# Block-wise pipelining of the layer-1 attention applications, with layer-0 head sums shared between GpSimd and VectorE

A Trainium2 kernel in raw Bass, reviewed for correctness before it was run.

## The reference

~~~python
import numpy as np
import jax
import jax.numpy as jnp
def _softmax(x, axis=-1):
    return jax.nn.softmax(x, axis=axis)
def _gelu(x):
    return jax.nn.gelu(x, approximate=True)
def _silu(x):
    return jax.nn.silu(x)
def _sigmoid(x):
    return jax.nn.sigmoid(x)
def _layernorm(x, axis=-1, eps=1e-05):
    m = jnp.mean(x, axis=axis, keepdims=True)
    v = jnp.var(x, axis=axis, keepdims=True)
    return (x - m) / jnp.sqrt(v + eps)
def _scatter_add(tgt, idx, src, axis=0):
    return tgt.at[idx].add(src)
def _segment_sum(src, seg, n):
    return jax.ops.segment_sum(src, seg, n)
kernel_name = 'mk_adj_preln_d4_adj_r2_131708'
def setup_inputs(seed: int=0):
    np.random.seed(seed)
    _w = jnp.asarray
    def _rec_inputs():
        import jax
        import jax.numpy as jnp
        _gk = jax.random.key(seed)
        x = -0.003407 + 1.001 * jax.random.normal(jax.random.fold_in(_gk, 1), (2048, 64), jnp.float32)
        _a = jax.random.bernoulli(jax.random.fold_in(_gk, 2), 0.0078125, (2048, 2048))
        adj = _a.astype(jnp.int32)
        return (x, adj)
    x, adj = _rec_inputs()
    def _L0_gnn_setup():
        import jax, jax.numpy as jnp
        import numpy as np
        N = 1024
        ATOM_D = 64
        H = 8
        NB = 8
        D = ATOM_D * H
        NEG_SLOPE = 0.2
        key = jax.random.key(seed)
        ks = jax.random.split(key, 12)
        inp = {'atom_embeddings': jax.random.normal(ks[0], (N, ATOM_D), dtype=jnp.float32), 'edges': jax.random.randint(ks[1], (N, N), -1, NB, dtype=jnp.int32), 'Qw': jax.random.normal(ks[2], (ATOM_D, D), dtype=jnp.float32) / np.sqrt(ATOM_D), 'Qb': jnp.zeros((D,), dtype=jnp.float32), 'Kw': jax.random.normal(ks[3], (ATOM_D, D), dtype=jnp.float32) / np.sqrt(ATOM_D), 'Kb': jnp.zeros((D,), dtype=jnp.float32), 'Vw': jax.random.normal(ks[4], (ATOM_D, D), dtype=jnp.float32) / np.sqrt(ATOM_D), 'Vb': jnp.zeros((D,), dtype=jnp.float32), 'a': jax.random.normal(ks[5], (NB, 2 * D, H), dtype=jnp.float32) * np.sqrt(2.0 / (2 * D + H)) * 1.414, 'Pw': jax.random.normal(ks[6], (D, ATOM_D), dtype=jnp.float32) / np.sqrt(D), 'Pb': jnp.zeros((ATOM_D,), dtype=jnp.float32)}
        return inp
    _L0_gnn_all = _L0_gnn_setup()
    _L0_gnn_in = {k: v for k, v in _L0_gnn_all.items() if k in ('Qw', 'Qb', 'Kw', 'Kb', 'Vw', 'Vb', 'a', 'Pw', 'Pb')}
    del _L0_gnn_all
    def _L1_gnn_setup():
        import jax, jax.numpy as jnp
        import numpy as np
        N = 2048
        OUT = 64
        EMB = 8
        K_TAYLOR = 4
        EPS = 1e-12
        key = jax.random.key(seed)
        k1, k2, k3, k4 = jax.random.split(key, 4)
        h = jax.random.normal(k1, (N, OUT), dtype=jnp.float32)
        adj = jax.random.randint(k2, (N, N), 0, 2, dtype=jnp.int32)
        w_k = jax.random.normal(k3, (OUT, EMB), dtype=jnp.float32)
        w_q = jax.random.normal(k4, (OUT, EMB), dtype=jnp.float32)
        return {'h': h, 'adj': adj, 'w_k': w_k, 'w_q': w_q}
    _L1_gnn_all = _L1_gnn_setup()
    _L1_gnn_in = {k: v for k, v in _L1_gnn_all.items() if k in ('w_k', 'w_q')}
    del _L1_gnn_all
    def _L2_gnn_setup():
        import jax, jax.numpy as jnp
        import numpy as np
        ALPHA = 0.2
        NEG_INF = -9000000000000000.0
        key = jax.random.key(seed)
        k1, k2, k3, k4 = jax.random.split(key, 4)
        N, F_IN, F_OUT = (512, 64, 64)
        h = jax.random.normal(k1, (N, F_IN), dtype=jnp.float32)
        adj = jax.random.randint(k2, (N, N), 0, 2, dtype=jnp.int32)
        lim_W = 1.414 * np.sqrt(6.0 / (F_IN + F_OUT))
        W = jax.random.uniform(k3, (F_IN, F_OUT), minval=-lim_W, maxval=lim_W, dtype=jnp.float32)
        lim_a = 1.414 * np.sqrt(6.0 / (2 * F_OUT + 1))
        a = jax.random.uniform(k4, (2 * F_OUT, 1), minval=-lim_a, maxval=lim_a, dtype=jnp.float32)
        return {'h': h, 'adj': adj, 'W': W, 'a': a}
    _L2_gnn_all = _L2_gnn_setup()
    _L2_gnn_in = {k: v for k, v in _L2_gnn_all.items() if k in ('W', 'a')}
    del _L2_gnn_all
    def _L3_gnn_setup():
        import jax, jax.numpy as jnp
        import numpy as np
        EPS = 1e-07
        def _mobius_add(x, y):
            x2 = jnp.sum(x * x, axis=-1, keepdims=True)
            y2 = jnp.sum(y * y, axis=-1, keepdims=True)
            xy = jnp.sum(x * y, axis=-1, keepdims=True)
            num = (1.0 + 2.0 * xy + y2) * x + (1.0 - x2) * y
            den = 1.0 + 2.0 * xy + x2 * y2
            return num / jnp.maximum(den, EPS)
        def _lambda_x(x):
            return 2.0 / jnp.clip(1.0 - jnp.sum(x * x, axis=-1, keepdims=True), EPS, None)
        def _logmap(y, x):
            u = _mobius_add(-x, y)
            un = jnp.clip(jnp.linalg.norm(u, axis=-1, keepdims=True), EPS, 1.0 - 1e-05)
            return 2.0 / _lambda_x(x) * jnp.arctanh(un) * (u / un)
        def _expmap(v, x):
            vn = jnp.clip(jnp.linalg.norm(v, axis=-1, keepdims=True), EPS, None)
            second = jnp.tanh(_lambda_x(x) * vn * 0.5) * (v / vn)
            return _mobius_add(x, second)
        key = jax.random.key(seed)
        k1, k2 = jax.random.split(key)
        N, D = (512, 64)
        u = jax.random.normal(k1, (N, D), dtype=jnp.float32)
        x = 0.5 * u / (1.0 + jnp.linalg.norm(u, axis=-1, keepdims=True))
        adj = jax.random.randint(k2, (N, N), 0, 2, dtype=jnp.int32)
        return {'x': x, 'adj': adj}
    _L3_gnn_all = _L3_gnn_setup()
    _L3_gnn_in = {k: v for k, v in _L3_gnn_all.items() if k in ()}
    del _L3_gnn_all
    return {'x': x, 'adj': adj, 'L0_gnn_Qw': _L0_gnn_in['Qw'], 'L0_gnn_Qb': _L0_gnn_in['Qb'], 'L0_gnn_Kw': _L0_gnn_in['Kw'], 'L0_gnn_Kb': _L0_gnn_in['Kb'], 'L0_gnn_Vw': _L0_gnn_in['Vw'], 'L0_gnn_Vb': _L0_gnn_in['Vb'], 'L0_gnn_a': _L0_gnn_in['a'], 'L0_gnn_Pw': _L0_gnn_in['Pw'], 'L0_gnn_Pb': _L0_gnn_in['Pb'], 'L1_gnn_w_k': _L1_gnn_in['w_k'], 'L1_gnn_w_q': _L1_gnn_in['w_q'], 'L2_gnn_W': _L2_gnn_in['W'], 'L2_gnn_a': _L2_gnn_in['a']}
def reference(x, adj, L0_gnn_Qw, L0_gnn_Qb, L0_gnn_Kw, L0_gnn_Kb, L0_gnn_Vw, L0_gnn_Vb, L0_gnn_a, L0_gnn_Pw, L0_gnn_Pb, L1_gnn_w_k, L1_gnn_w_q, L2_gnn_W, L2_gnn_a):
    import jax
    import jax.numpy as jnp
    def _L0_gnn_ref(atom_embeddings, edges, Qw, Qb, Kw, Kb, Vw, Vb, a, Pw, Pb):
        import jax, jax.numpy as jnp
        import numpy as np
        N = 1024
        ATOM_D = 64
        H = 8
        NB = 8
        D = ATOM_D * H
        NEG_SLOPE = 0.2
        n, d = atom_embeddings.shape
        nb, two_d, h = a.shape
        D_ = two_d // 2
        Q = atom_embeddings @ Qw + Qb
        K = atom_embeddings @ Kw + Kb
        V = atom_embeddings @ Vw + Vb
        A1 = a[:, :D_, :]
        A2 = a[:, D_:, :]
        S1 = jnp.einsum('id,kdh->ikh', Q, A1)
        S2 = jnp.einsum('jd,kdh->jkh', K, A2)
        kidx = jnp.clip(edges, 0, nb - 1)
        rows = jnp.arange(n)
        e = S1[rows[:, None], kidx] + S2[rows[None, :], kidx]
        valid = (edges >= 0)[..., None]
        e = jnp.where(valid, jax.nn.leaky_relu(e, negative_slope=NEG_SLOPE), 0.0)
        attn = jax.nn.softmax(e, axis=1)
        Vh = V.reshape(n, h, d)
        out = jnp.einsum('ijh,jhd->ihd', attn, Vh).reshape(n, h * d)
        return out @ Pw + Pb
    def _L1_gnn_ref(h, adj, w_k, w_q):
        import jax, jax.numpy as jnp
        import numpy as np
        N = 2048
        OUT = 64
        EMB = 8
        K_TAYLOR = 4
        EPS = 1e-12
        h = h - h.mean(axis=-1, keepdims=True)
        h = h / jnp.maximum(jnp.linalg.norm(h, axis=-1, keepdims=True), EPS)
        k = h @ w_k
        q = h @ w_q
        scores = k @ q.T / jnp.sqrt(jnp.float32(EMB))
        a_att = jax.nn.softmax(scores, axis=-1)
        a = adj.astype(jnp.float32) * a_att
        a = a / a.sum(axis=-1, keepdims=True)
        result = a
        fact = 1.0
        for i in range(2, K_TAYLOR):
            a = a @ a
            fact = fact * i
            result = result + a / fact
        return result @ h
    def _L2_gnn_ref(h, adj, W, a):
        import jax, jax.numpy as jnp
        import numpy as np
        ALPHA = 0.2
        NEG_INF = -9000000000000000.0
        F_OUT = W.shape[1]
        Wh = h @ W
        a1, a2 = (a[:F_OUT, 0], a[F_OUT:, 0])
        e = (Wh @ a1)[:, None] + (Wh @ a2)[None, :]
        e = jax.nn.leaky_relu(e, negative_slope=ALPHA)
        scores = jnp.where(adj > 0, e, jnp.float32(NEG_INF))
        attention = jax.nn.softmax(scores, axis=1)
        h_prime = attention @ Wh
        return jax.nn.elu(h_prime)
    def _L3_gnn_ref(x, adj):
        import jax, jax.numpy as jnp
        import numpy as np
        EPS = 1e-07
        def _mobius_add(x, y):
            x2 = jnp.sum(x * x, axis=-1, keepdims=True)
            y2 = jnp.sum(y * y, axis=-1, keepdims=True)
            xy = jnp.sum(x * y, axis=-1, keepdims=True)
            num = (1.0 + 2.0 * xy + y2) * x + (1.0 - x2) * y
            den = 1.0 + 2.0 * xy + x2 * y2
            return num / jnp.maximum(den, EPS)
        def _lambda_x(x):
            return 2.0 / jnp.clip(1.0 - jnp.sum(x * x, axis=-1, keepdims=True), EPS, None)
        def _logmap(y, x):
            u = _mobius_add(-x, y)
            un = jnp.clip(jnp.linalg.norm(u, axis=-1, keepdims=True), EPS, 1.0 - 1e-05)
            return 2.0 / _lambda_x(x) * jnp.arctanh(un) * (u / un)
        def _expmap(v, x):
            vn = jnp.clip(jnp.linalg.norm(v, axis=-1, keepdims=True), EPS, None)
            second = jnp.tanh(_lambda_x(x) * vn * 0.5) * (v / vn)
            return _mobius_add(x, second)
        mask = adj > 0
        logs = jax.vmap(lambda xi: _logmap(x, xi))(x)
        v = jnp.sum(jnp.where(mask[..., None], logs, 0.0), axis=1)
        return _expmap(v, x)
    h = jnp.maximum(_layernorm(x, axis=-1), 0.0)
    x = x + _L0_gnn_ref(h, adj, L0_gnn_Qw, L0_gnn_Qb, L0_gnn_Kw, L0_gnn_Kb, L0_gnn_Vw, L0_gnn_Vb, L0_gnn_a, L0_gnn_Pw, L0_gnn_Pb)
    h = jnp.maximum(_layernorm(x, axis=-1), 0.0)
    x = x + _L1_gnn_ref(h, adj, L1_gnn_w_k, L1_gnn_w_q)
    h = jnp.maximum(_layernorm(x, axis=-1), 0.0)
    x = x + _L2_gnn_ref(h, adj, L2_gnn_W, L2_gnn_a)
    h = jnp.maximum(_layernorm(x, axis=-1), 0.0)
    x = x + _L3_gnn_ref(h, adj)
    return x
_drawn_inputs = setup_inputs
def setup_inputs(seed=0):
    import zlib
    import numpy as np
    out = dict(_drawn_inputs(seed))
    spreads = {'L0_gnn_Qb': (0.0, 2.0),
     'L0_gnn_Kb': (0.0, 2.0),
     'L0_gnn_Vb': (0.0, 0.1),
     'L0_gnn_Pb': (0.0, 0.1)}
    factors = {'L0_gnn_Qw': 3.097}
    for name, (base, spread) in spreads.items():
        noise = np.random.default_rng([zlib.crc32(name.encode()), seed]).standard_normal(out[name].shape)
        drawn = base * np.exp(spread * noise) if base else spread * noise
        out[name] = jnp.asarray(drawn.astype(out[name].dtype))
    for name, factor in factors.items():
        out[name] = (out[name] * factor).astype(out[name].dtype)
    return out
~~~

## The kernel before

This version passed the check below.

Parts that the change does not touch are left out, as marked.

~~~python
import math
from contextlib import ExitStack
import concourse.bass as bass
from concourse import mybir
P = 128
ALU = mybir.AluOpType
ACT = mybir.ActivationFunctionType
AX = mybir.AxisListType
F32 = mybir.dt.float32
BF16 = mybir.dt.bfloat16
U8 = mybir.dt.uint8
I32 = mybir.dt.int32
LN_EPS = 1e-5
NORM_EPS = 1e-12
BALL_EPS = 1e-7
SLOPE = 0.2
MASKED = -9e15
def gnn_stack(nc, x_d, adj_d, Qw, Qb, Kw, Kb, Vw, Vb, a_rel, Pw, Pb, w_k, w_q, W2, a2, out_d):
    N, D = x_d.shape
    NT = N // P
    H = a_rel.shape[2]
    DM = Qw.shape[1]
    DC = DM // P
    REL = 2
    E = w_k.shape[1]
    HALF = 512
    TW = 2 * HALF
    NB = N // TW
    PARTS = 3
    DA = D + 1
    DX = D + 2
    RING = 16
    BLOCKS = N // HALF
    PER_HEAD = BLOCKS * NT
    PAIR = 2 * PER_HEAD
    SLOTS = 4
    NQ = 2 * REL * H
    ctx = ExitStack()
    with ctx:
        def sb(name, shape, dt=F32):
            return ctx.enter_context(nc.sbuf_tensor(name, shape, dt))
# ... lines 42 to 45 left out
        hT = sb("hT", [P, N])
        work = sb("work", [P, NT, D])
        ident = sb("ident", [P, P])
        identb = sb("identb", [P, P], BF16)
# ... lines 50 to 71 left out
        used0 = at[0]
        per_head = ring.rearrange("p r n -> p (r n)").rearrange("p (t h d) -> p t h d", t=NT, h=H)
        assert used0 <= NT * N
        at[0] = 0
# ... lines 76 to 88 left out
        NADJ = RING * HALF * 2 // N
        eT = big[:, :].rearrange("p (t n) -> p t n", t=NT)
        Q_PART, K_PART = (0, 1, 0, 2, 0, 1), (0, 0, 1, 0, 2, 1)
        ER = len(Q_PART) * E
        qT, kT = op_l[:, 0, :], op_r[:, 0, :]
        y = sb("y_nat", [P, NT, D])
        wflat = work[:, :, :].rearrange("p t d -> p (t d)")
        KQ = NT * 2 * E
        kq, kq_rem = wflat[:, 0:KQ], wflat[:, KQ:2 * KQ]
        kq_part = wflat[:, 2 * KQ:2 * KQ + 3 * KQ // 2].bitcast(BF16).rearrange("p (c n) -> p c n", c=PARTS)
        kq_slot = y[:, :, :].rearrange("p t d -> p (t d)")[:, 0:NT * ER].bitcast(BF16)\
            .rearrange("p (w t e) -> p w t e", w=2, t=NT)
        yT = hT
        at[0] = 0
        lhs3 = part(N)
        rden = part(N)
        rdis = part(N)
        NW = 8
        wA = part(NW * HALF).rearrange("p (r n) -> p r n", r=NW)
        wB = part(NW * HALF).rearrange("p (r n) -> p r n", r=NW)
        wC = part(NW * HALF).rearrange("p (r n) -> p r n", r=NW)
        wD = part(NW * HALF).rearrange("p (r n) -> p r n", r=NW)
        assert at[0] <= NT * N
        at[0] = 3 * N
        g3 = part(2 * NT * DX).rearrange("p (v t d) -> p v t d", v=2, t=NT)
        at[0] = 3 * N
        z = part(NT * DX).rearrange("p (t d) -> p t d", t=NT)
        w3 = part(NT * D).rearrange("p (t d) -> p t d", t=NT)
        ps = ctx.enter_context(nc.psum_tensor("ps", [P, 8, HALF], F32))
        psb = ps[:, :, :].rearrange("p b n -> p (b n)").bitcast(BF16).rearrange("p (b n) -> p b n", b=8)
        split_d = nc.dram_tensor("split_scratch", [NQ, PARTS, N], BF16, kind="Internal").ap()
        split2_d = nc.dram_tensor("split2_scratch", [4, PARTS, N], BF16, kind="Internal").ap()
        m_d = nc.dram_tensor("max_scratch", [H, N], F32, kind="Internal").ap()
        m2_d = nc.dram_tensor("max2_scratch", [1, N], F32, kind="Internal").ap()
        vp_d = nc.dram_tensor("value_scratch", [H, P, NT * DA], F32, kind="Internal").ap()
        names = """x_in w_in a_in l12_in rows_in staged0 staged1 valued0 valued1 rows_out split_out m_out vp_out
# ... lines 125 to 128 left out
            scores scores_seen selected relus leaked shifted weights products acc_free
            out_turned out_taken half_sums quarter_sums head_sums x_ready norm_sq norm_rt kq_done kq_ready kqn_done kqn_read big_ready
            kq_t big_b big_s big_bias e_scores e_exp e_masked e_products y_read y_turned y_ready y_products
            ops2 wh_done wh_ready s2_done x2 den dis den_c dis_c logs ratio ratioc un l1 l2 art scl scl_e wgt wm3 turned3 mirrored sums
            z_read z_turned z_ready v_sq v_rt th_in th sec_done g_ready g_turned g_read""".split()
        s = {n: ctx.enter_context(nc.semaphore(n)) for n in names}
        adj_in = [ctx.enter_context(nc.semaphore(f"adj_in{n}")) for n in range(NADJ)]
        staged = [s["staged0"], s["staged1"]]
        valued = [s["valued0"], s["valued1"]]
        STAGED = 16 * (4 * 2 + 1)
        def bc(v, n=D):
            return v.unsqueeze(2).to_broadcast([P, NT, n])
        def row_group(op, b, g, r0, n):
            return op[32 * g + r0:32 * g + r0 + n, b, :]
        block = ctx.enter_context(nc.Block())
        @block.sync
        def _(sp):
            def stage(b, sq, s2q, m_row):
                sp.dma_start(mrow[:, b, :], m_row.to_broadcast([P, N])).then_inc(staged[b], 16)
                for g in range(4):
                    sp.dma_start(row_group(op_l, b, g, 0, PARTS), s2q(g // 2)).then_inc(staged[b], 16)
# ... lines 150 to 159 left out
            sp.dma_start(pw[:, :, :], Pw.rearrange("(c p) n -> p c n", p=P)).then_inc(s["a_in"], 16)
            sp.dma_start(pb[:, :], Pb.rearrange("(o n) -> o n", o=1).to_broadcast([P, D])).then_inc(s["l12_in"], 16)
            sp.dma_start(wkq[:, 0:E], w_k).then_inc(s["l12_in"], 16)
            sp.dma_start(wkq[:, E:2 * E], w_q).then_inc(s["l12_in"], 16)
# ... lines 164 to 190 left out
            with sp.Fori(1, H // 2) as i:
                for b in range(2):
                    sp.wait_ge(s["acc_free"], i * (2 * BLOCKS) + (b - 1) * BLOCKS)
                    stage_head(b, i * 2 + b)
                    stage_values(b, vp_d[bass.ds(i * 2 + b, 1), :, :].rearrange("o p n -> (o p) n"))
# ... lines 196 to 202 left out
            sp.wait_ge(s["m_out"], 32)
            sp.dma_start(mrow[:, 0, :], m2_d[0:1, :].to_broadcast([P, N])).then_inc(s["ops2"], 16)
            sp.wait_ge(s["rows_out"], 16 * (NQ * PARTS * NT // P + 2))
            sp.wait_ge(s["ones"], 5)
            for g in range(4):
                sp.dma_start(row_group(op_l, 0, g, 0, PARTS), split2_d[2 + g // 2, :, :]).then_inc(s["ops2"], 16)
                sp.dma_start(row_group(op_r, 0, g, PARTS, PARTS), split2_d[g // 2, :, :]).then_inc(s["ops2"], 16)
            sp.wait_ge(s["x_ready"], 4)
            sp.dma_start(out_d.rearrange("(t p) d -> p t d", p=P), x[:, :, :]).then_inc(s["out_done"], 16)
            sp.wait_ge(s["out_done"], 16)
        TILES0 = H * PER_HEAD
        ADJ_FIRST = 3
        PROLOGUE = ([("adj", t) for t in range(ADJ_FIRST)] + [("hT", 0)]
                    + [("value", 0), ("value", 1), ("adj", 3), ("value", 2), ("value", 3), ("adj", 4), ("value", 4),
                       ("adj", 5), ("max", 0), ("value", 5), ("max", 1), ("value", 6), ("max", 2), ("value", 7)]
                    + [x for t in range(6, NT) for x in ([("value", t + 2)] if t + 2 < NT else []) + [("adj", t)]])
        TILES3 = [(jt, c) for jt in range(NT) for c in range(jt // (HALF // P), BLOCKS)[::-1 if jt else 1]]
        n3 = len(TILES3)
        MIRROR = [c > jt // (HALF // P) for jt, c in TILES3]
        MIRRORS = [sum(MIRROR[:k + 1]) for k in range(n3)]
        LAG_T, LAG_M, LAG_S = 4, 5, 6
        LAG_W, LAG_P = 5, 7
        @block.gpsimd
        def _(pool):
            for t in range(NADJ):
                pool.dma_start(adjb[:, t, :], adj_d[t * P:(t + 1) * P, :]).then_inc(adj_in[t], 16)
            pool.memset(ident[:, :], 0.0).then_inc(s["ids"], 1)
            pool.memset(identb[:, :], 0.0).then_inc(s["ids"], 1)
            pool.wait_ge(s["ids"], 2)
            for m in (ident, identb):
                pool.affine_select(out=m[:, :], in_=m[:, :], compare_op=ALU.not_equal, fill=1.0, base=0,
                                   pattern=[[-1, P]], channel_multiplier=1).then_inc(s["ids2"], 1)
            pool.memset(op_l[:, :, :], 1.0).then_inc(s["ones"], 1)
            pool.memset(op_r[:, :, :], 1.0).then_inc(s["ones"], 1)
            pool.memset(onesf[:, :], 1.0).then_inc(s["ones"], 1)
            for t in range(NADJ, NT):
                pool.wait_ge(s["adj_turned"], 2 * (t - NADJ + 1))
                pool.dma_start(adjb[:, t % NADJ, :], adj_d[t * P:(t + 1) * P, :])\
                    .then_inc(adj_in[t % NADJ], 16)
            def shift(k, kk, b):
                i0 = kk // NT % BLOCKS * HALF
                pool.wait_ge(s["leaked"], k + 1)
                pool.tensor_tensor(ring[:, kk % RING, :], ring[:, kk % RING, :], mrow[:, b, i0:i0 + HALF],
                                   ALU.subtract).then_inc(s["shifted"], 1)
            with pool.Fori(0, H // 2) as i:
                for kk in range(PAIR):
                    shift(i * PAIR + kk, kk, kk // PER_HEAD)
            for t in range(NT):
                v = per_head[:, t, :, :]
                pool.wait_ge(s["out_taken"], t + 1)
                pool.tensor_tensor(v[:, 0:4, :], v[:, 0:4, :], v[:, 4:8, :], ALU.add).then_inc(s["half_sums"], 1)
                pool.wait_ge(s["half_sums"], t + 1)
                pool.tensor_tensor(v[:, 0:2, :], v[:, 0:2, :], v[:, 2:4, :], ALU.add).then_inc(s["quarter_sums"], 1)
                pool.wait_ge(s["quarter_sums"], t + 1)
                pool.tensor_tensor(y[:, t, :], v[:, 0, :], v[:, 1, :], ALU.add).then_inc(s["head_sums"], 1)
            pool.wait_ge(s["big_bias"], 1)
            pool.wait_ge(s["e_products"], NB * NT)
            pool.memset(op_l[:, :, :], 1.0).then_inc(s["ones"], 1)
            pool.memset(op_r[:, :, :], 1.0).then_inc(s["ones"], 1)
            for kk in range(PER_HEAD):
                shift(TILES0 + kk, kk, 0)
            for k in range(n3 + 1):
                if k < n3:
                    u = k % NW
                    pool.wait_ge(s["logs"], 2 * k + 2)
                    pool.tensor_tensor(wB[:, u, :], wB[:, u, :], wA[:, u, :], ALU.subtract).then_inc(s["ratio"], 1)
                if k >= 1:
                    u = (k - 1) % NW
                    pool.wait_ge(s["l2"], k)
                    pool.tensor_tensor(wD[:, u, :], wD[:, u, :], wC[:, u, :], ALU.subtract).then_inc(s["art"], 1)
        @block.vector
        def _(dve):
# ... lines 275 to 279 left out
            def ts(out, in_, s1, s2, o0, o1=None):
                if o1 is None:
                    return dve.tensor_scalar(out, in_, s1, None, o0)
                return dve.tensor_scalar(out, in_, s1, s2, o0, o1)
# ... lines 284 to 286 left out
            def root(dst, var):
                ts(stat[:, 4, :], var, 1.0, None, ALU.mult).then_inc(s["ln_var"], 1)
                roots[0] += 1
                dve.wait_ge(s["ln_std"], roots[0])
                link(dve.reciprocal(stat[:, 6, :], stat[:, 5, :]))
                link(tt(stat[:, 6, :], stat[:, 6, :], var, ALU.mult))
                link(tt(stat[:, 6, :], stat[:, 6, :], stat[:, 5, :], ALU.add))
                link(ts(stat[:, 6, :], stat[:, 6, :], 0.5, None, ALU.mult))
                link(dve.reciprocal(dst, stat[:, 6, :]))
            def center(v):
                link(dve.reduce_sum(stat[:, 0, :], v, AX.X))
                link(ts(stat[:, 0, :], stat[:, 0, :], 1.0 / D, None, ALU.mult))
                link(tt(work[:, :, :], v, bc(stat[:, 0, :]), ALU.subtract))
            def sum_squares(dst, v, scratch):
                link(tt(scratch, v, v, ALU.mult))
                link(dve.reduce_sum(dst, scratch, AX.X))
            def layer_norm(last=True):
                center(x[:, :, :])
                sum_squares(stat[:, 1, :], work[:, :, :], h[:, :, 0:D])
                link(ts(stat[:, 1, :], stat[:, 1, :], 1.0 / D, LN_EPS, ALU.mult, ALU.add))
                root(stat[:, 2, :], stat[:, 1, :])
                link(tt(work[:, :, :], work[:, :, :], bc(stat[:, 2, :]), ALU.mult))
                r = ts(h[:, :, 0:D], work[:, :, :], 0.0, None, ALU.max)
                if last:
                    r.then_inc(s["h_ready"], 1)
                else:
                    link(r)
            def split3(src, rem, dst):
# ... lines 315 to 318 left out
                dve.tensor_copy(dst[:, :, 2, :], rem).then_inc(s["split_ready"], 1)
            def copy_h(n, rows):
                dve.wait_ge(s["h_turned"], n)
                dve.tensor_copy(hT[0:rows, 0:N // 2], ps[0:rows, 0:2, :].rearrange("p b n -> p (b n)"))\
# ... lines 323 to 342 left out
            RH = REL * H
            dve.reduce_max(small[:, 0:RH], s_nat[:, RH:2 * RH, :], AX.X).then_inc(s["mx_done"], 1)
            dve.wait_ge(s["mx_read"], 1)
            link(dve.reduce_max(small[0:RH, 20:21], ps[0:RH, 7, 0:P], AX.X))
# ... lines 347 to 358 left out
            HB = NT // 2
# ... lines 360 to 363 left out
            def select(k, kk):
                jt, i0 = kk % NT, kk // NT % BLOCKS * HALF
                dve.wait_ge(s["scores"], k + 1)
                dve.sem_inc(s["scores_seen"], 1)
                dve.copy_predicated(ps[:, kk % SLOTS, :], mask[:, jt, i0:i0 + HALF], ps[:, 4 + kk % 2, :])\
                    .then_inc(s["selected"], 1)
            def leak(k, kk):
                r = ring[:, kk % RING, :]
                dve.wait_ge(s["relus"], k + 1)
                dve.scalar_tensor_tensor(r, ps[:, kk % SLOTS, :], SLOPE, r, ALU.mult, ALU.add)\
                    .then_inc(s["leaked"], 1)
            def take_sums(k, kk, head):
                blk = kk // NT
                dve.wait_ge(s["products"], k + 1)
                dst = outT[0:DA, bass.ds(head, 1), :] if not isinstance(head, int) else outT[0:DA, head:head + 1, :]
                i0 = blk % BLOCKS * HALF
                dve.tensor_copy(dst.rearrange("p o n -> p (o n)")[:, i0:i0 + HALF], ps[0:DA, 6 + blk % 2, :])\
                    .then_inc(s["acc_free"], 1)
            def tiles(base, n, head0, carried, drain):
                for kk in range(n + (LAG_P + 2 if drain else 0)):
                    if kk < n:
                        select(base + kk, kk)
# ... lines 386 to 388 left out
                    if e % NT == NT - 1 and (e >= 0 or carried) and e < n:
                        if e == NT - 1 and not carried and n == PAIR:
                            dve.wait_ge(s["vp_out"], 16 * (H - 2))
                            for b in range(2):
# ... lines 393 to 398 left out
            dve.wait_ge(s["l12_in"], 16 * 5)
            link(tt(x[:, :, :], x[:, :, :], pb[:, :].unsqueeze(1).to_broadcast([P, NT, D]), ALU.add))
            for t in range(NT):
                q = 2 * (t % 2)
                dve.wait_ge(s["out_turned"], t + 1)
                pv = ps[:, q:q + 2, :].rearrange("p b (h d) -> p (b h) d", d=P)
                if t >= 2:
                    dve.wait_ge(s["out_taken"], t - 1)
                den = stat[:, 6:7, t % 2 * H:(t % 2 + 1) * H].rearrange("p o h -> p (o h)")
                link(dve.reciprocal(den, pv[:, :, D]))
                dve.tensor_tensor(per_head[:, t, :, :], pv[:, :, 0:D], den.unsqueeze(2).to_broadcast([P, H, D]), ALU.mult)\
                    .then_inc(s["out_taken"], 1)
            dve.wait_ge(s["head_sums"], NT)
            link(tt(x[:, :, :], x[:, :, :], y[:, :, :], ALU.add))
            layer_norm(last=False)
            center(h[:, :, 0:D])
            sum_squares(stat[:, 1, :], work[:, :, :], h[:, :, 0:D])
            link(ts(stat[:, 1, :], stat[:, 1, :], NORM_EPS ** 2, None, ALU.max))
            root(stat[:, 2, :], stat[:, 1, :])
            link(ts(stat[:, 2, :], stat[:, 2, :], 1.0 / NORM_EPS, None, ALU.min))
            tt(h[:, :, 0:D], work[:, :, :], bc(stat[:, 2, :]), ALU.mult).then_inc(s["h_ready"], 1)
            copy_h(2, DA)
            dve.wait_ge(s["kqn_done"], 1)
            link(dve.tensor_copy(kq, ps[:, 4, 0:KQ]))
            link(dve.tensor_copy(kq_part[:, 0, :], kq))
# ... lines 424 to 432 left out
            link(tt(kq_rem, kq, kq, ALU.mult))
            link(dve.reduce_sum(stat[:, 0:2, :].rearrange("p a t -> p (a t)"), kq_rem.rearrange("p (m e) -> p m e", e=E), AX.X))
            dve.reduce_max(small[:, 0:2], stat[:, 0:2, :].rearrange("p a t -> p (a t)").rearrange("p (t w) -> p w t", w=2),
                           AX.X).then_inc(s["mx_done"], 1)
            dve.wait_ge(s["kq_t"], 1)
            dve.tensor_copy(qT[0:ER, :].rearrange("p (b n) -> p b n", b=2), psb[0:ER, 0:2, :]).then_inc(s["kq_ready"], 1)
            dve.wait_ge(s["big_ready"], 1)
            link(dve.reduce_max(small[0:1, 2:4], ps[0:1, 5, 0:2 * P].rearrange("p (w n) -> p w n", w=2), AX.X))
            tt(small[0:1, 4:5], small[0:1, 2:3], small[0:1, 3:4], ALU.mult).then_inc(s["big_b"], 1)
            dve.wait_ge(s["big_s"], 1)
            ts(small[:, 6:7], ps[:, 5, 2 * P:2 * P + 1], -1.0, None, ALU.mult).then_inc(s["big_bias"], 1)
            for k in range(NB * NT):
                jt, b = k // NB, k % NB
                e = eT[:, jt, b * TW:(b + 1) * TW]
                dve.wait_ge(s["e_exp"], k + 1)
                tt(e, e, mask[:, jt, b * TW:(b + 1) * TW], ALU.mult).then_inc(s["e_masked"], 1)
            def take_y(n, halves):
                dve.wait_ge(s["e_products"] if n == 0 else s["y_products"], NB * NT if n == 0 else n)
                rows = DA if n == 0 else P
                dve.tensor_copy(yT[0:rows, 0:TW], ps[0:rows, 4:6, :].rearrange("p b n -> p (b n)")).then_inc(s["y_read"], 1)
                dve.wait_ge(s["y_turned"], n + 1)
                v = ps[:, 0:4, :].rearrange("p b (t d) -> p (b t) d", d=P)
                if n == 0:
                    link(dve.reciprocal(stat[:, 3, :], v[:, :, D]))
                    tt(y[:, :, :], v[:, :, 0:D], bc(stat[:, 3, :]), ALU.mult).then_inc(s["y_ready"], 1)
                else:
                    link(dve.reduce_sum(work[:, :, :], v.rearrange("p t (w d) -> p t d w", w=2), AX.X))
                    tt(y[:, :, :], work[:, :, :], bc(stat[:, 3, :]), ALU.mult).then_inc(s["y_ready"], 1)
                dve.wait_ge(s["y_ready"], n + 1)
            for n in range(4):
                take_y(n, n > 0)
                c = (1.0, 0.5, None, 1.0 / 6.0)[n]
                if c is not None:
                    link(dve.scalar_tensor_tensor(x[:, :, :], y[:, :, :], c, x[:, :, :], ALU.mult, ALU.add))
            dve.wait_ge(s["w_turned"], 2)
            dve.tensor_copy(w2T[:, :], ps[0:D, 4, 0:D]).then_inc(s["w_copied"], 1)
            dve.wait_ge(s["wa_done"], 2)
            dve.tensor_copy(w2a[:, :], ps[0:D, 5, 0:2]).then_inc(s["wall_ready"], 1)
            layer_norm()
            copy_h(3, DA)
            dve.wait_ge(s["s2_done"], 1)
            s2v = s_nat[:, 0:4, :]
            dve.memset(s2v[:, 0:1, :], 0.0)
            dve.memset(s2v[:, 2:3, :], MASKED / SLOPE)
            link(dve.tensor_copy(s2v.rearrange("p (r w) t -> p r w t", w=2)[:, :, 1, :],
                                 ps[:, 5, 16:16 + 2 * NT].rearrange("p (t q) -> p q t", q=2)))
            split3(s2v, s_rem[:, 0:4, :], split[:, 0:4, :, :])
            dve.reduce_max(small[:, 0:1], s_nat[:, 3, :], AX.X).then_inc(s["mx_done"], 1)
            dve.wait_ge(s["mx_read"], 2)
            dve.reduce_max(small[0:1, 20:21], ps[0:1, 4, 0:P], AX.X).then_inc(s["mxrow"], 1)
            dve.wait_ge(s["mxb"], 2)
            link(dve.tensor_copy(small[:, 40:41], ps[:, 4, P:P + 1]))
            link(ts(m_nat[:, 0, :], s_nat[:, 1, :], small[:, 40:41], None, ALU.add))
            link(ts(m_tmp[:, 1, :], m_nat[:, 0, :], SLOPE, None, ALU.mult))
            tt(m_tmp[:, 0, :], m_nat[:, 0, :], m_tmp[:, 1, :], ALU.max).then_inc(s["m_ready"], 1)
# ... lines 488 to 497 left out
            v = ps[:, 0:4, :].rearrange("p b (t d) -> p (b t) d", d=P)
            link(dve.reciprocal(stat[:, 3, :], v[:, :, D]))
            link(tt(y[:, :, :], v[:, :, 0:D], bc(stat[:, 3, :]), ALU.mult))
            ts(work[:, :, :], y[:, :, :], 0.0, None, ALU.min).then_inc(s["x2"], 1)
            link(dve.scalar_tensor_tensor(x[:, :, :], y[:, :, :], 0.0, x[:, :, :], ALU.max, ALU.add))
            dve.wait_ge(s["x2"], 2)
            link(dve.scalar_tensor_tensor(x[:, :, :], work[:, :, :], 1.0, x[:, :, :], ALU.subtract, ALU.add))
            layer_norm(last=False)
            link(tt(work[:, :, :], h[:, :, 0:D], h[:, :, 0:D], ALU.mult))
            link(dve.reduce_sum(h[:, :, DA:DX].rearrange("p t o -> p (t o)"), work[:, :, :], AX.X))
            for v in range(2):
                ts(g3[:, v, :, 0:D], h[:, :, 0:D], -2.0, None, ALU.mult)
# ... lines 510 to 516 left out
            LO, HI = 2.0 * math.log(BALL_EPS), 2.0 * math.log(1.0 - 1e-5)
# ... lines 518 to 553 left out
            dve.wait_ge(s["sums"], n3)
            dve.tensor_copy(yT[0:DX, 0:TW], ps[0:DX, 4:6, :].rearrange("p b n -> p (b n)")).then_inc(s["y_read"], 1)
            dve.wait_ge(s["z_turned"], 1)
            link(dve.tensor_copy(z[:, :, :], ps[:, 0:4, :].rearrange("p b (t d) -> p (b t) d", d=P)[:, :, 0:DX]))
# ... lines 558 to 578 left out
            link(tt(stat[:, 7, :], stat[:, 7, :], c2, ALU.mult))
            dve.reciprocal(stat[:, 3, :], stat[:, 7, :]).then_inc(s["th_in"], 1)
            dve.wait_ge(s["th"], 1)
            link(tt(stat[:, 5, :], stat[:, 5, :], stat[:, 7, :], ALU.mult))
# ... lines 583 to 595 left out
            link(tt(x[:, :, :], x[:, :, :], work[:, :, :], ALU.add))
            tt(x[:, :, :], x[:, :, :], y[:, :, :], ALU.add).then_inc(s["x_ready"], 4)
        @block.scalar
        def _(act):
            def root(n):
                act.wait_ge(s["ln_var"], n)
                act.activation(stat[:, 5, :], stat[:, 4, :], ACT.Sqrt).then_inc(s["ln_std"], 1)
            def copy_h(n, rows):
                act.wait_ge(s["h_turned"], n)
                act.activation(hT[0:rows, N // 2:N], ps[0:rows, 2:4, :].rearrange("p b n -> p (b n)"), ACT.Copy)\
                    .then_inc(s["hT_ready"], 1)
            HB = NT // 2
            def adj_out(t, w):
                act.wait_ge(s["adj_turned"], 2 * t + w + 1)
                act.activation(mask[:, w * HB:(w + 1) * HB, t * P:(t + 1) * P],
                               psb[:, (2 * (t % 2) if t >= ADJ_FIRST else 2) + w, :].rearrange("p (j n) -> p j n", n=P),
                               ACT.Copy).then_inc(s["adj_copied_b"], 1)
            def value_out(t):
                act.wait_ge(s["vp_done"], t + 1)
                act.activation(vp[:, :, t, 0:D], ps[:, 5 + t % 2, :].rearrange("p (h d) -> p h d", h=H), ACT.Copy)\
                    .then_inc(s["vp_read"], 1)
            for kind, t in PROLOGUE:
                if kind == "adj":
                    for w in range(2):
                        if w or t < NT // 2:
                            adj_out(t, w)
                elif kind == "value":
                    value_out(t)
                elif kind == "hT":
                    root(1)
                    copy_h(1, DA)
            def tiles(base, n, carried, drain):
                for kk in range(n + (LAG_W if drain else 0)):
                    if kk < n:
                        k = base + kk
# ... lines 631 to 645 left out
            copy_h(2, DA)
            act.wait_ge(s["kq_t"], 2)
            act.activation(kT[0:ER, :].rearrange("p (b n) -> p b n", b=2), psb[0:ER, 2:4, :], ACT.Copy)\
                .then_inc(s["kq_ready"], 1)
            act.wait_ge(s["big_b"], 1)
            act.activation(small[0:1, 5:6], small[0:1, 4:5], ACT.Sqrt, scale=1.0 / E).then_inc(s["big_b"], 1)
            act.wait_ge(s["big_bias"], 1)
            for k in range(NB * NT):
                jt, b, p2 = k // NB, k % NB, k % 2
                act.wait_ge(s["e_scores"], k + 1)
                act.activation(eT[:, jt, b * TW:(b + 1) * TW], ps[:, 2 * p2:2 * p2 + 2, :].rearrange("p b n -> p (b n)"),
                               ACT.Exp, bias=small[:, 6:7], scale=1.0 / math.sqrt(E)).then_inc(s["e_exp"], 1)
            for n in range(4):
                act.wait_ge(s["e_products"] if n == 0 else s["y_products"], NB * NT if n == 0 else n)
                rows = DA if n == 0 else P
                act.activation(yT[0:rows, TW:N], ps[0:rows, 6:8, :].rearrange("p b n -> p (b n)"), ACT.Copy)\
                    .then_inc(s["y_read"], 1)
            root(4)
            copy_h(3, DA)
            tiles(TILES0, PER_HEAD, False, True)
            act.wait_ge(s["x2"], 1)
            act.activation(work[:, :, :], work[:, :, :], ACT.Exp).then_inc(s["x2"], 1)
            root(5)
            act.preload_act_table_set("natural_log_exp_and_others")
            act.wait_ge(s["g_turned"], 1)
            act.activation(rden[0:DX, :], ps[0:DX, 4:8, :].rearrange("p b n -> p (b n)"), ACT.Copy)\
                .then_inc(s["g_read"], 1)
            for k in range(n3 + 2):
                if k < n3:
# ... lines 675 to 691 left out
            act.wait_ge(s["sums"], n3)
            act.activation(yT[0:DX, TW:N], ps[0:DX, 6:8, :].rearrange("p b n -> p (b n)"), ACT.Copy).then_inc(s["y_read"], 1)
            root(6)
            act.wait_ge(s["th_in"], 1)
            act.activation(stat[:, 5, :], stat[:, 3, :], ACT.Tanh).then_inc(s["th"], 1)
        @block.tensor
        def _(pe):
            def turn(dst_bank, src, rows, sem, n=NT):
                for t in range(n):
                    r = pe.transpose(ps[0:rows, dst_bank + t // 4, t % 4 * P:(t % 4 + 1) * P], src(t), ident[:, :])
                r.then_inc(sem, 1)
            pe.wait_ge(s["ids2"], 2)
# ... lines 704 to 708 left out
            RH = REL * H
            HB = NT // 2
            nblk = NQ * PARTS * NT // P
            def adj_in_rows(t):
                pe.wait_ge(adj_in[t % NADJ], 16 * (t // NADJ + 1))
                before = t - 1 if t <= ADJ_FIRST else t - 2
                if t == ADJ_FIRST + 1:
                    before = t - 2
# ... lines 717 to 804 left out
            def tiles(base, n, step, acc, carried, drain):
                for kk in range(n + (LAG_P if drain else 0)):
# ... lines 807 to 811 left out
                    if mm >= 0:
                        aggregate(base + mm, mm, acc, carried, step)
                    elif carried:
                        aggregate(base + mm, mm + PAIR, acc - 2 * BLOCKS, carried, None)
            pe.wait_ge(s["adj_copied"], NT - HB)
            pe.wait_ge(s["adj_copied_b"], NT + HB)
            pe.wait_ge(s["m_copied"], 1)
            tiles(0, PAIR, 0, 0, False, False)
            with pe.Fori(1, H // 2) as i:
                tiles(i * PAIR, PAIR, i, i * (2 * BLOCKS), True, False)
            tiles(TILES0, 0, None, H * BLOCKS, True, True)
            pe.wait_ge(s["acc_free"], H * BLOCKS)
            for t in range(NT):
                if t >= 2:
                    pe.wait_ge(s["out_taken"], t - 1)
                for hh in range(H):
                    r = pe.transpose(ps[:, 2 * (t % 2) + hh // 4, hh % 4 * P:hh % 4 * P + DA],
# ... lines 829 to 847 left out
            pe.wait_ge(s["kq_ready"], 2)
            for k in range(NB * NT + 3):
                if k < NB * NT:
                    jt, b, p2 = k // NB, k % NB, k % 2
                    if k >= 2:
                        pe.wait_ge(s["e_exp"], k - 1)
                    for w in range(2):
                        m = pe.matmul(ps[:, 2 * p2 + w, :], qT[0:ER, jt * P:(jt + 1) * P],
                                      kT[0:ER, b * TW + w * HALF:b * TW + (w + 1) * HALF], start=True, stop=True)
                    m.then_inc(s["e_scores"], 1)
                if k >= 3:
                    mm = k - 3
                    jt, b = mm // NB, mm % NB
                    pe.wait_ge(s["e_masked"], mm + 1)
                    for w in range(2):
                        m = pe.matmul(ps[0:DA, 4 + 2 * b + w, :], h[:, jt, 0:DA], eT[:, jt, b * TW + w * HALF:b * TW + (w + 1) * HALF],
                                      start=(jt == 0), stop=(jt == NT - 1))
                    m.then_inc(s["e_products"], 1)
            def turn_y(n, rows):
                pe.wait_ge(s["y_read"], 2 * n + 2)
                for t in range(NT):
                    r = pe.transpose(ps[:, t // 4, t % 4 * P:t % 4 * P + rows], yT[0:rows, t * P:(t + 1) * P],
                                     ident[0:rows, 0:rows])
                r.then_inc(s["y_turned"], 1)
            turn_y(0, DA)
            for n in range(1, 4):
                pe.wait_ge(s["y_ready"], n)
                for jp in range(NT // 2):
                    for c in range(4):
                        for w in range(2):
                            jt = 2 * jp + w
                            m = pe.matmul(ps[w * D:(w + 1) * D, 4 + c, :], y[:, jt, :], eT[:, jt, c * HALF:(c + 1) * HALF],
                                          start=(jp == 0), stop=(jp == NT // 2 - 1))
                m.then_inc(s["y_products"], 1)
                turn_y(n, P)
            pe.transpose(ps[0:D, 4, 0:D], w2[:, :], ident[0:D, 0:D]).then_inc(s["w_turned"], 1)
            pe.wait_ge(s["w_copied"], 2)
            pe.matmul(ps[0:D, 5, 0:2], w2T[:, :], a12[:, :], start=True, stop=True).then_inc(s["wa_done"], 1)
            pe.wait_ge(s["h_ready"], 3)
            turn(0, lambda t: h[:, t, 0:DA], DA, s["h_turned"])
            pe.wait_ge(s["hT_ready"], 6)
            pe.wait_ge(s["wall_ready"], 2)
            for t in range(NT):
                m = pe.matmul(ps[:, 5, 16 + 2 * t:18 + 2 * t], hT[0:D, t * P:(t + 1) * P], w2a[:, :], start=True, stop=True)
            m.then_inc(s["s2_done"], 1)
            pe.wait_ge(s["mx_done"], 3)
            pe.transpose(ps[0:1, 4, 0:P], small[:, 0:1], ident[:, :]).then_inc(s["mx_read"], 1)
# ... lines 895 to 909 left out
            pe.wait_ge(s["wh_ready"], 1)
            tiles(TILES0, PER_HEAD, None, H * BLOCKS, False, True)
            pe.wait_ge(s["acc_free"], (H + 1) * BLOCKS)
            for t in range(NT):
                r = pe.transpose(ps[:, t // 4, t % 4 * P:t % 4 * P + DA], outT[0:DA, 0, t * P:(t + 1) * P],
# ... lines 915 to 940 left out
                if m >= 0:
                    u, (jt, c) = m % NW, TILES3[m]
                    pe.wait_ge(s["wm3"], m + 1)
                    r = pe.matmul(ps[0:DX, 4 + c, :], h[:, jt, :], wC[:, u, :], start=(jt == 0),
                                  stop=(jt == (c + 1) * (HALF // P) - 1))
                    if MIRROR[m]:
                        pe.wait_ge(s["mirrored"], MIRRORS[m])
                        for j in range(HALF // P):
                            r = pe.matmul(ps[0:DX, 4 + jt * P // HALF, jt * P % HALF:jt * P % HALF + P],
                                          h[:, c * (HALF // P) + j, :], wA[:, u, j * P:(j + 1) * P],
                                          start=False, stop=False)
                    r.then_inc(s["sums"], 1)
            pe.wait_ge(s["y_read"], 10)
            for t in range(NT):
                r = pe.transpose(ps[:, t // 4, t % 4 * P:t % 4 * P + DX], yT[0:DX, t * P:(t + 1) * P], ident[0:DX, 0:DX])
            r.then_inc(s["z_turned"], 1)
_INS = ['x', 'adj', 'L0_gnn_Qw', 'L0_gnn_Qb', 'L0_gnn_Kw', 'L0_gnn_Kb', 'L0_gnn_Vw', 'L0_gnn_Vb', 'L0_gnn_a',
        'L0_gnn_Pw', 'L0_gnn_Pb', 'L1_gnn_w_k', 'L1_gnn_w_q', 'L2_gnn_W', 'L2_gnn_a']
def kernel(**inputs):
    import numpy as _np
    import concourse.bacc as _bacc
    from concourse import mybir as _mybir
    from concourse.bass_utils import run_bass_kernel_spmd as _run
    nc = _bacc.Bacc("TRN2", target_bir_lowering=False, num_devices=1)
    arrays, args = {}, []
    for name in _INS:
        a = _np.ascontiguousarray(inputs[name])
        arrays[f"in_{name}_dram"] = a
        args.append(nc.dram_tensor(f"in_{name}_dram", a.shape, _mybir.dt.from_np(a.dtype), kind="ExternalInput").ap())
    out = nc.dram_tensor("out_dram", inputs["x"].shape, _mybir.dt.float32, kind="ExternalOutput").ap()
# ... lines 971 to 974 left out
~~~

## The change

The four applications of the layer-1 attention matrix become a pipeline over four 512-column blocks, so that ScalarE evacuation, TensorE transposes and VectorE scaling overlap with the next matmuls. The result alternates between `y` and the first 64 columns of `h`, so one application can be written while the previous one is still being read. ScalarE now does every PSUM-to-`yT` copy of these applications. In layer 0, VectorE takes every fourth head sum as one reduction, which shortens the GpSimd chain.

~~~diff
--- before.py
+++ after.py
@@ -98,8 +98,11 @@
         kq_part = wflat[:, 2 * KQ:2 * KQ + 3 * KQ // 2].bitcast(BF16).rearrange("p (c n) -> p c n", c=PARTS)
         kq_slot = y[:, :, :].rearrange("p t d -> p (t d)")[:, 0:NT * ER].bitcast(BF16)\
             .rearrange("p (w t e) -> p w t e", w=2, t=NT)
         yT = hT
+        Y = [y[:, :, :], h[:, :, 0:D], y[:, :, :], h[:, :, 0:D]]
+        APPS = len(Y)
+        TB = HALF // P
         at[0] = 0
         lhs3 = part(N)
         rden = part(N)
         rdis = part(N)
@@ -215,8 +218,9 @@
         PROLOGUE = ([("adj", t) for t in range(ADJ_FIRST)] + [("hT", 0)]
                     + [("value", 0), ("value", 1), ("adj", 3), ("value", 2), ("value", 3), ("adj", 4), ("value", 4),
                        ("adj", 5), ("max", 0), ("value", 5), ("max", 1), ("value", 6), ("max", 2), ("value", 7)]
                     + [x for t in range(6, NT) for x in ([("value", t + 2)] if t + 2 < NT else []) + [("adj", t)]])
+        POOL_SUMS = [t for t in range(NT) if t % 4 != 3]
         TILES3 = [(jt, c) for jt in range(NT) for c in range(jt // (HALF // P), BLOCKS)[::-1 if jt else 1]]
         n3 = len(TILES3)
         MIRROR = [c > jt // (HALF // P) for jt, c in TILES3]
         MIRRORS = [sum(MIRROR[:k + 1]) for k in range(n3)]
@@ -246,15 +250,16 @@
                                    ALU.subtract).then_inc(s["shifted"], 1)
             with pool.Fori(0, H // 2) as i:
                 for kk in range(PAIR):
                     shift(i * PAIR + kk, kk, kk // PER_HEAD)
-            for t in range(NT):
+            for t in POOL_SUMS:
                 v = per_head[:, t, :, :]
+                n = POOL_SUMS.index(t)
                 pool.wait_ge(s["out_taken"], t + 1)
                 pool.tensor_tensor(v[:, 0:4, :], v[:, 0:4, :], v[:, 4:8, :], ALU.add).then_inc(s["half_sums"], 1)
-                pool.wait_ge(s["half_sums"], t + 1)
+                pool.wait_ge(s["half_sums"], n + 1)
                 pool.tensor_tensor(v[:, 0:2, :], v[:, 0:2, :], v[:, 2:4, :], ALU.add).then_inc(s["quarter_sums"], 1)
-                pool.wait_ge(s["quarter_sums"], t + 1)
+                pool.wait_ge(s["quarter_sums"], n + 1)
                 pool.tensor_tensor(y[:, t, :], v[:, 0, :], v[:, 1, :], ALU.add).then_inc(s["head_sums"], 1)
             pool.wait_ge(s["big_bias"], 1)
             pool.wait_ge(s["e_products"], NB * NT)
             pool.memset(op_l[:, :, :], 1.0).then_inc(s["ones"], 1)
@@ -407,9 +412,12 @@
                 den = stat[:, 6:7, t % 2 * H:(t % 2 + 1) * H].rearrange("p o h -> p (o h)")
                 link(dve.reciprocal(den, pv[:, :, D]))
                 dve.tensor_tensor(per_head[:, t, :, :], pv[:, :, 0:D], den.unsqueeze(2).to_broadcast([P, H, D]), ALU.mult)\
                     .then_inc(s["out_taken"], 1)
-            dve.wait_ge(s["head_sums"], NT)
+                if t not in POOL_SUMS:
+                    dve.wait_ge(s["out_taken"], t + 1)
+                    link(dve.reduce_sum(y[:, t, :], per_head[:, t, :, :].rearrange("p h d -> p d h"), AX.X))
+            dve.wait_ge(s["head_sums"], len(POOL_SUMS))
             link(tt(x[:, :, :], x[:, :, :], y[:, :, :], ALU.add))
             layer_norm(last=False)
             center(h[:, :, 0:D])
             sum_squares(stat[:, 1, :], work[:, :, :], h[:, :, 0:D])
@@ -445,26 +453,27 @@
                 jt, b = k // NB, k % NB
                 e = eT[:, jt, b * TW:(b + 1) * TW]
                 dve.wait_ge(s["e_exp"], k + 1)
                 tt(e, e, mask[:, jt, b * TW:(b + 1) * TW], ALU.mult).then_inc(s["e_masked"], 1)
-            def take_y(n, halves):
-                dve.wait_ge(s["e_products"] if n == 0 else s["y_products"], NB * NT if n == 0 else n)
-                rows = DA if n == 0 else P
-                dve.tensor_copy(yT[0:rows, 0:TW], ps[0:rows, 4:6, :].rearrange("p b n -> p (b n)")).then_inc(s["y_read"], 1)
-                dve.wait_ge(s["y_turned"], n + 1)
-                v = ps[:, 0:4, :].rearrange("p b (t d) -> p (b t) d", d=P)
+            def take_y(n, c):
+                dve.wait_ge(s["y_turned"], n * BLOCKS + c + 1)
+                v = ps[:, c, :].rearrange("p (t d) -> p t d", d=P)
+                of = slice(c * TB, (c + 1) * TB)
+                per_row = stat[:, 3, of]
                 if n == 0:
-                    link(dve.reciprocal(stat[:, 3, :], v[:, :, D]))
-                    tt(y[:, :, :], v[:, :, 0:D], bc(stat[:, 3, :]), ALU.mult).then_inc(s["y_ready"], 1)
+                    link(dve.reciprocal(per_row, v[:, :, D]))
+                    v = v[:, :, 0:D]
                 else:
-                    link(dve.reduce_sum(work[:, :, :], v.rearrange("p t (w d) -> p t d w", w=2), AX.X))
-                    tt(y[:, :, :], work[:, :, :], bc(stat[:, 3, :]), ALU.mult).then_inc(s["y_ready"], 1)
-                dve.wait_ge(s["y_ready"], n + 1)
-            for n in range(4):
-                take_y(n, n > 0)
-                c = (1.0, 0.5, None, 1.0 / 6.0)[n]
-                if c is not None:
-                    link(dve.scalar_tensor_tensor(x[:, :, :], y[:, :, :], c, x[:, :, :], ALU.mult, ALU.add))
+                    link(dve.reduce_sum(work[:, of, :], v.rearrange("p t (w d) -> p t d w", w=2), AX.X))
+                    v = work[:, of, :]
+                tt(Y[n][:, of, :], v, per_row.unsqueeze(2).to_broadcast([P, TB, D]), ALU.mult).then_inc(s["y_ready"], 1)
+            for n in range(APPS):
+                for c in range(BLOCKS):
+                    take_y(n, c)
+                weight = (1.0, 0.5, None, 1.0 / 6.0)[n]
+                if weight is not None:
+                    dve.wait_ge(s["y_ready"], (n + 1) * BLOCKS)
+                    link(dve.scalar_tensor_tensor(x[:, :, :], Y[n], weight, x[:, :, :], ALU.mult, ALU.add))
             dve.wait_ge(s["w_turned"], 2)
             dve.tensor_copy(w2T[:, :], ps[0:D, 4, 0:D]).then_inc(s["w_copied"], 1)
             dve.wait_ge(s["wa_done"], 2)
             dve.tensor_copy(w2a[:, :], ps[0:D, 5, 0:2]).then_inc(s["wall_ready"], 1)
@@ -654,13 +663,17 @@
                 jt, b, p2 = k // NB, k % NB, k % 2
                 act.wait_ge(s["e_scores"], k + 1)
                 act.activation(eT[:, jt, b * TW:(b + 1) * TW], ps[:, 2 * p2:2 * p2 + 2, :].rearrange("p b n -> p (b n)"),
                                ACT.Exp, bias=small[:, 6:7], scale=1.0 / math.sqrt(E)).then_inc(s["e_exp"], 1)
-            for n in range(4):
-                act.wait_ge(s["e_products"] if n == 0 else s["y_products"], NB * NT if n == 0 else n)
-                rows = DA if n == 0 else P
-                act.activation(yT[0:rows, TW:N], ps[0:rows, 6:8, :].rearrange("p b n -> p (b n)"), ACT.Copy)\
-                    .then_inc(s["y_read"], 1)
+            for n in range(APPS):
+                for c in range(BLOCKS):
+                    if n == 0:
+                        act.wait_ge(s["e_products"], NB * NT)
+                    else:
+                        act.wait_ge(s["y_products"], (n - 1) * BLOCKS + c + 1)
+                    rows = DA if n == 0 else P
+                    act.activation(yT[0:rows, c * HALF:(c + 1) * HALF], ps[0:rows, 4 + c, :], ACT.Copy)\
+                        .then_inc(s["y_read"], 1)
             root(4)
             copy_h(3, DA)
             tiles(TILES0, PER_HEAD, False, True)
             act.wait_ge(s["x2"], 1)
@@ -862,25 +875,34 @@
                     for w in range(2):
                         m = pe.matmul(ps[0:DA, 4 + 2 * b + w, :], h[:, jt, 0:DA], eT[:, jt, b * TW + w * HALF:b * TW + (w + 1) * HALF],
                                       start=(jt == 0), stop=(jt == NT - 1))
                     m.then_inc(s["e_products"], 1)
-            def turn_y(n, rows):
-                pe.wait_ge(s["y_read"], 2 * n + 2)
-                for t in range(NT):
-                    r = pe.transpose(ps[:, t // 4, t % 4 * P:t % 4 * P + rows], yT[0:rows, t * P:(t + 1) * P],
+            def turn_y(n, c):
+                rows = DA if n == 0 else P
+                pe.wait_ge(s["y_read"], n * BLOCKS + c + 1)
+                if n >= 1:
+                    pe.wait_ge(s["y_ready"], (n - 1) * BLOCKS + c + 1)
+                for j in range(TB):
+                    r = pe.transpose(ps[:, c, j * P:j * P + rows], yT[0:rows, (c * TB + j) * P:(c * TB + j + 1) * P],
                                      ident[0:rows, 0:rows])
                 r.then_inc(s["y_turned"], 1)
-            turn_y(0, DA)
-            for n in range(1, 4):
-                pe.wait_ge(s["y_ready"], n)
-                for jp in range(NT // 2):
-                    for c in range(4):
+            for n in range(1, APPS):
+                for c in range(BLOCKS):
+                    pe.wait_ge(s["y_read"], (n - 1) * BLOCKS + c + 1)
+                    for jp in range(NT // 2):
+                        if c == 0:
+                            for b in {1: {0: (0, 1), 2: (2,), 4: (3,)}}.get(n, {2: (3,)}).get(jp, ()):
+                                turn_y(n - 1, b)
+                            pe.wait_ge(s["y_ready"], (n - 1) * BLOCKS + jp * 2 // TB + 1)
+                        elif jp == 2:
+                            turn_y(n, c - 1)
                         for w in range(2):
                             jt = 2 * jp + w
-                            m = pe.matmul(ps[w * D:(w + 1) * D, 4 + c, :], y[:, jt, :], eT[:, jt, c * HALF:(c + 1) * HALF],
+                            m = pe.matmul(ps[w * D:(w + 1) * D, 4 + c, :], Y[n - 1][:, jt, :],
+                                          eT[:, jt, c * HALF:(c + 1) * HALF],
                                           start=(jp == 0), stop=(jp == NT // 2 - 1))
-                m.then_inc(s["y_products"], 1)
-                turn_y(n, P)
+                    m.then_inc(s["y_products"], 1)
+            turn_y(APPS - 1, BLOCKS - 1)
             pe.transpose(ps[0:D, 4, 0:D], w2[:, :], ident[0:D, 0:D]).then_inc(s["w_turned"], 1)
             pe.wait_ge(s["w_copied"], 2)
             pe.matmul(ps[0:D, 5, 0:2], w2T[:, :], a12[:, :], start=True, stop=True).then_inc(s["wa_done"], 1)
             pe.wait_ge(s["h_ready"], 3)
@@ -949,9 +971,9 @@
                             r = pe.matmul(ps[0:DX, 4 + jt * P // HALF, jt * P % HALF:jt * P % HALF + P],
                                           h[:, c * (HALF // P) + j, :], wA[:, u, j * P:(j + 1) * P],
                                           start=False, stop=False)
                     r.then_inc(s["sums"], 1)
-            pe.wait_ge(s["y_read"], 10)
+            pe.wait_ge(s["y_read"], APPS * BLOCKS + 2)
             for t in range(NT):
                 r = pe.transpose(ps[:, t // 4, t % 4 * P:t % 4 * P + DX], yT[0:DX, t * P:(t + 1) * P], ident[0:DX, 0:DX])
             r.then_inc(s["z_turned"], 1)
 _INS = ['x', 'adj', 'L0_gnn_Qw', 'L0_gnn_Qb', 'L0_gnn_Kw', 'L0_gnn_Kb', 'L0_gnn_Vw', 'L0_gnn_Vb', 'L0_gnn_a',
~~~

## The check

The check is the build for the chip, then a run in the instruction-level simulator with its race detector on. The run must end, and the outputs must be finite and agree with the reference within bounds. The ways it can end:

A. it passes
B. a data race: two accesses to the same memory (SBUF, PSUM or DRAM) that nothing orders, a PSUM bank conflict among them
C. a semaphore race: a wait that different increments can meet, or an increment or clear that is not ordered with a wait and can change what the wait sees
D. deadlock or hang: instructions wait on each other for ever, whether the build finds the cycle, the simulator stops, or the run times out
E. NaN or inf turns up in an output or on the way
F. wrong values: finite, but they differ from the reference by more than the check allows
G. a read of memory that was never written or still holds another tile's data, or an access out of bounds
H. the build refuses the kernel: no space, an operand or instruction that the hardware rules do not allow, or a check of the builder such as low-precision accumulation
I. the chip stops the program with an error

## The review, before the run

With N=2048: NT=16, BLOCKS=4, TB=4, APPS=4.

**Head sums.** `POOL_SUMS` holds 12 tiles; t=3, 7, 11, 15 go to VectorE.
- GpSimd waits `half_sums` and `quarter_sums` by index `n + 1`, not by tile number, so the counts are dense. `head_sums` ends at 12 and VectorE waits for `len(POOL_SUMS)`.
- VectorE's reduction follows `dve.wait_ge(s["out_taken"], t + 1)` and is linked before `x + y`. The two engines' head sums touch different `t` slices of `per_head` and `y`.
- The view `p h d -> p d h` reduces the 8 heads into 64 values, which is the right shape.

**Semaphore counts.**
- `y_read` is 4n+c+1, from ScalarE alone in this layer. Layer 3 adds two, and the last wait is 18.
- `y_products` is 4(n-1)+c+1, incremented inside the `c` loop.
- `y_turned` must rise in (n,c) order. App 1, c=0 emits (0,0), (0,1), (0,2), (0,3). Each later `c` emits (n,c-1) at jp=2. The next app emits (n-1,3) at jp=2, and (3,3) comes last. That makes 16 in order.

**Deadlock.**
- In app 2, c=0, the `y_ready` waits are 5, 6, 7, 8 at jp=0, 2, 4, 6. Value 8 needs `take_y(1,3)`, whose transpose is issued at jp=2, before that wait. Value 7 needs `turn_y(1,2)`, issued in app 1, c=3.
- In app 1, the transposes at jp=0, 2, 4 precede waits 1, 2, 3, and 4 follows at jp=6.
- ScalarE waits only for blocks already issued. No cycle appears.

**PSUM banks 4–7.** Matmuls for (n,c) wait `y_read >= 4(n-1)+c+1`, so the previous contents of that bank have been copied. ScalarE reads only after that block's `y_products`. VectorE no longer reads these banks here.

**PSUM banks 0–3.** `turn_y(n,c)` waits for `y_ready` of (n-1,c), which follows VectorE's last read of bank c. The first use comes after all exponentials, through `e_exp`, `e_masked` and `e_products`. Transposes inside an open accumulation go to another bank, so they cannot clear its written bits. The two `w` groups of one bank occupy partitions 0–63 and 64–127; the Trainium skill's PSUM page says groups in different quadrants of a bank are independent.

**`yT` reuse.** ScalarE writes app n block c after `y_products(n,c)`. `turn_y(n-1,c)` precedes that matmul, and TensorE has by then waited for the `y_ready` that follows the transpose. Rows 64–127 are all written before the 128-row transposes.

**`y`/`h` alternation.** `Y[n]` shares storage with `Y[n-2]`, which app n-1 reads. The write follows `y_turned(n,c)`, hence `y_products(n,c)`, hence all of app n-1. `Y[1]` overwrites `h` only after every `e_products` matmul. The ones column D is untouched, and layer 2 rebuilds `h[:, :, 0:D]` from `x`. The accumulation into `x` waits `y_ready >= 4(n+1)` and is linked.

**`work` and `stat[:, 3]`.** Block slices are disjoint. Reuse of `work` block c in the next app is ordered through `y_ready`, `turn_y` and `y_turned`. The reciprocals are linked and kept.

**Numerics.** Weights 1, 1/2, none, 1/6 on applications 1, 2, 3, 4 match a + a²/2 + a⁴/6. Block c covers row tiles 4c..4c+3, and `jp * 2 // TB` selects the right block. App 0 reads only the 65 columns written per transpose.

**Least trusted place.** Increment totals changed for `y_turned` (4 to 16), `y_ready` (4 to 16) and `head_sums` (16 to 12). A stale constant in code not shown, for example around the layer-2 output transposes, would release too early or never. The visible later `y_read` wait was updated, and layer 0 has its own `out_turned` semaphore that layer 2 could reuse. No visible line contradicts the new totals.

A 0.86, B 0.05, C 0.02, D 0.02, E 0.01, F 0.02, G 0.01, H 0.01, I 0.00

Forecast: A

## The result

The version passed the check.

## Which parts matter

Each of these was run through the same check:

- the change without its part at lines 250 to 411 (from `for t in range(NT):`) of the kernel before: passed the check
- the change without its part at lines 449 to 466 (from `def take_y(n, halves):`) of the kernel before: failed with a data race ("PsumBankConflict: PSUM bank conflict (core 0): Activation READ(ps) and the earlier DVE READ(ps) both use PSUM bank 4, partitions 0-31, and nothing orders them: the earlier instruction is DVE instruction #1229 and engine Activation is only synchronized with DVE instructions through #1228. Two engines may not access one 2048-byte PSUM bank within the same 32-partition quadrant at the same time, reads included and whether or not their bytes overlap (here partitions 0-64 on DVE and 0-64 on Activation): the bank is one single-ported RAM per partition and the ")
- the change without its part at lines 866 to 953 (from `def turn_y(n, rows):`) of the kernel before: failed with a data race ("RaceCondition: Single-core race (core 0) / READ(hT) without proper synchronization with prior op WRITE(hT) which is Activation instruction #1106, but this READ is only synchronized with Activation instructions through #1105. / Prior Instruction I-6108 : ACT Activation wait:S[e_products]>=32 out=[dt.float32@hT_set+1024:[[2048, 65], [1, 512]]] in=[dt.float32@ps_set+3072:[[4096, 65], [1, 512]], 0, 1, 0] func=ActivationFunctionType.Copy  update:S[y_read]++1")

## Why

The pass rests on TensorE, ScalarE and VectorE all counting per 512-column block. Two partial runs show what happens when one engine keeps its old part.

**`yT`, ScalarE to TensorE.** ScalarE now makes four copies per application. `pe.wait_ge(s["y_read"], n * BLOCKS + c + 1)` asks for exactly the copy of the block that is about to be turned.
- With the old TensorE part, `turn_y(0, DA)` waits for 2 and then reads all 16 tiles.
- The tool names the unordered write: `hT_set+1024` from `ps_set+3072`. That is column 1024 and bank 6, so block c=2.
- The read is ordered only through the instruction before it. A count of 2 covers only c=0 and c=1, so the numbers agree.

**Banks 4–7 have one evacuating engine.** ScalarE alone reads `ps[0:rows, 4 + c, :]`. With the old VectorE part, `ps[0:rows, 4:6, :]` is also read by VectorE after `e_products` reaches 32. The tool reported two unordered reads of bank 4, partitions 0-64. Both sides only read, and it is still a conflict. Before TensorE overwrites a bank, `pe.wait_ge(s["y_read"], (n - 1) * BLOCKS + c + 1)` proves that the copy is finished.

**Banks 0–3.** `turn_y(n, c)` for n ≥ 1 waits for `y_ready` of the previous application's block. At every visible call this is already implied: application n, c=0 waits at jp=6 for `y_ready` ≥ 4n, and every `turn_y(n, ...)` stands later in TensorE's code.

**No cycle.** In application 2, c=0, TensorE issues `turn_y(1, 3)` at jp=2 and waits for `y_ready` ≥ 8 at jp=6. VectorE can reach 8 only after that transpose. Were the transpose placed after the jp=6 wait, TensorE would wait for VectorE, and VectorE for a transpose that TensorE had not reached (not run). In application 1 the four transposes come at jp=0, 0, 2 and 4, before the wait for 4 at jp=6.

**Alternating `Y`.** `turn_y(1, 0)` is issued at c=1, jp=2, so VectorE may write result block 0 while application 1 still reads all of `Y[0]`. A single `y` would be overwritten under those matmuls (not run). With two buffers, `take_y(n, c)` for n ≥ 1 writes storage that TensorE last read in application n-1. The `y_turned` it waits for comes later in TensorE's order.

**`work` without a wait.** Application index 2 has weight `None`, so VectorE does not wait for its own `y_ready` there. The next write of `work[:, of, :]` follows `y_turned`, which TensorE raises only after it has seen that block's `y_ready`.

**Later total.** `y_read` ends layer 1 at 16 and layer 3 adds 2, matching `APPS * BLOCKS + 2`.

**Head sums.** Putting the original head sums back also passed, so the pipeline does not need this part.

The two failing runs mix old and new sides. They show that the VectorE and TensorE parts belong with the rest of the pipeline. They do not show that any single wait is necessary, nor that the pipeline is faster. `link` and the other omitted lines are covered only by the passing runs.

## On a chip

The two groups `w` (even and odd row tiles) accumulate in one bank at partitions 0–63 and 64–127; the Trainium skill's PSUM page reports groups in different quadrants of a bank as independent on trn2, so that layout has support beyond the simulator. Nothing shown is a chip run, so timing under real engine skew and the gain from the overlap remain open.

## The review in hindsight

The forecast was right. The deciding steps were the per-block counts ("`y_read` is 4n+c+1, from ScalarE alone in this layer") and the statement that VectorE "no longer reads these banks here". The two failing partial runs break at these places: one gives the old `y_read` count, the other brings back VectorE's reads of banks 4 and 5.

The deadlock paragraph also placed `turn_y(1,3)` before the `y_ready` wait of 8, which is the placement that matters.

For banks 0–3 the review rests on the `y_ready` wait inside `turn_y`, which is correct. The wait at jp=6 of c=0 gives the same order at every visible call.

The place named as least trusted, a stale total in omitted code, was a fair reservation; the pass closed it.

## What to carry to other kernels

When a semaphore's unit changes from one increment per pass to one per block, rewrite every wait on it with the new unit, including a far later wait on the running total. When an evacuation moves to another engine, remove the old engine's reads in the same change: two unordered reads of one PSUM bank and quadrant already count as a conflict. Where a consumer loop also issues the producer's next step, check in code order that the step stands before the wait that depends on it.
